# A change to a kernel

A Trainium2 kernel in Tile. Each change is traced through the code before it is run; then its result is given, and at the end why.

## The inputs

From the reference program:

~~~python
kernel_name = 'mk_adj_preln_d2_adj_64_eb52b3'
_drawn_inputs = setup_inputs
def setup_inputs(seed: int = 0):
    np.random.seed(seed)
    _w = jnp.asarray
    def _rec_inputs():
        import jax
        import jax.numpy as jnp
        _gk = jax.random.key(seed)
        x = -0.006082 + 1.001 * jax.random.normal(jax.random.fold_in(_gk, 1), (128, 128, 64), jnp.float32)
        _a = jax.random.bernoulli(jax.random.fold_in(_gk, 2), 0.0625, (128, 128, 128))
        _a = jnp.logical_or(_a, jnp.swapaxes(_a, -1, -2))
        _a = jnp.logical_or(_a, jnp.eye(128, dtype=bool))
        _af = _a.astype(jnp.float32)
        _af = _af * jax.random.uniform(jax.random.fold_in(_gk, 3), (128, 128, 128), jnp.float32, 0.05, 4.42607)
        adj = _af
        return x, adj
    x, adj = _rec_inputs()
    def _L0_gnn_setup():
        import jax, jax.numpy as jnp
        import numpy as np
        key = jax.random.key(seed)
        ks = jax.random.split(key, 6)
        B, N, F, H, O = (2, 512, 64, 192, 64)
        x = jax.random.normal(ks[0], (B, N, F), dtype=jnp.float32)
        adj = jax.random.normal(ks[1], (B, N, N), dtype=jnp.float32)
        W1 = jax.random.normal(ks[2], (2 * F, H), dtype=jnp.float32) * (1.0 / np.sqrt(2 * F))
        b1 = jax.random.normal(ks[3], (H,), dtype=jnp.float32) * 0.02
        W2 = jax.random.normal(ks[4], (H, O), dtype=jnp.float32) * (1.0 / np.sqrt(H))
        b2 = jax.random.normal(ks[5], (O,), dtype=jnp.float32) * 0.02
        return {'x': x, 'adj': adj, 'W1': W1, 'b1': b1, 'W2': W2, 'b2': b2}
    _L0_gnn_all = _L0_gnn_setup()
    _L0_gnn_in = {k: v for k, v in _L0_gnn_all.items() if k in ('W1', 'b1', 'W2', 'b2', )}
    del _L0_gnn_all
    def _L1_gnn_setup():
        import jax, jax.numpy as jnp
        import numpy as np
        B, N, F_IN, F_OUT = (32, 2048, 64, 64)
        key = jax.random.key(seed)
        k1, k2, k3 = jax.random.split(key, 3)
        vertices = jax.random.normal(k1, (B, N, F_IN), dtype=jnp.float32)
        g_mat = jax.random.uniform(k2, (B, N, N), dtype=jnp.float32)
        W = jax.random.normal(k3, (F_OUT, F_IN), dtype=jnp.float32) * (1.0 / np.sqrt(F_IN))
        return {'vertices': vertices, 'g_mat': g_mat, 'W': W}
    _L1_gnn_all = _L1_gnn_setup()
    _L1_gnn_in = {k: v for k, v in _L1_gnn_all.items() if k in ('W', )}
    del _L1_gnn_all
    return {
        "x": x,
        "adj": adj,
        "L0_gnn_W1": _L0_gnn_in["W1"],
        "L0_gnn_b1": _L0_gnn_in["b1"],
        "L0_gnn_W2": _L0_gnn_in["W2"],
        "L0_gnn_b2": _L0_gnn_in["b2"],
        "L1_gnn_W": _L1_gnn_in["W"],
    }
def setup_inputs(seed=0):
    import zlib
    import numpy as np
    out = dict(_drawn_inputs(seed))
    spreads = {}
    factors = {}
    for name, (base, spread) in spreads.items():
        noise = np.random.default_rng([zlib.crc32(name.encode()), seed]).standard_normal(out[name].shape)
        drawn = base * np.exp(spread * noise) if base else spread * noise
        out[name] = jnp.asarray(drawn.astype(out[name].dtype))
    for name, factor in factors.items():
        out[name] = (out[name] * factor).astype(out[name].dtype)
    return out
~~~

## The kernel

This version passes the check below.

~~~python
from contextlib import ExitStack
import concourse.bass as bass
import concourse.tile as tile
from concourse import mybir
from concourse.masks import make_identity
from concourse._compat import with_exitstack
F32 = mybir.dt.float32
BF16 = mybir.dt.bfloat16
I32 = mybir.dt.int32
AF = mybir.ActivationFunctionType
ALU = mybir.AluOpType
AX = mybir.AxisListType
PSUM = bass.MemoryType.PSUM
BIG = 128.0
def dense_path(tc, x, adj, W1, b1, W2, b2, W, out):
    nc = tc.nc
    B, N, F = x.shape
    H = W1.shape[1]
    O = W2.shape[1]
    P = 128
    HC = H // 2
    NJ = 4
    EPS = 1e-5
    with ExitStack() as ctx:
        const = ctx.enter_context(tc.tile_pool(name="dconst", bufs=1))
        work = ctx.enter_context(tc.tile_pool(name="dwork", bufs=2))
        ps = ctx.enter_context(tc.tile_pool(name="dps", bufs=2, space=PSUM))
        ident = const.tile([P, P], F32, tag="dident", name="dident")
        make_identity(nc, ident)
        eps = const.tile([P, 1], F32, tag="deps", name="deps")
        nc.gpsimd.memset(eps, EPS)
        wa = const.tile([F, H], F32, tag="dwa", name="dwa")
        wb = const.tile([F, H], F32, tag="dwb", name="dwb")
        w2 = const.tile([HC, 2, O], F32, tag="dw2", name="dw2")
        b1c = const.tile([HC, 2], F32, tag="db1", name="db1")
        b2s = const.tile([P, O], F32, tag="db2", name="db2")
        wl = const.tile([O, F], F32, tag="dwl", name="dwl")
        wlt = const.tile([F, O], F32, tag="dwlt", name="dwlt")
        nc.sync.dma_start(wa, W1[0:F, :])
        nc.sync.dma_start(wb, W1[F : 2 * F, :])
        nc.sync.dma_start(w2, W2.rearrange("(c h) o -> h c o", h=HC))
        nc.sync.dma_start(b1c, b1.rearrange("(c h) -> h c", h=HC))
        nc.sync.dma_start(b2s, b2.unsqueeze(0).to_broadcast([P, O]))
        nc.sync.dma_start(wl, W)
        pw = ps.tile([F, O], F32, tag="dsm", name="dpw")
        nc.tensor.transpose(pw, wl, ident[0:O, 0:O])
        nc.vector.tensor_copy(wlt, pw)
        def norm(src, tag):
            sm = work.tile([P, 1], F32, tag="dsmm", name=f"dsm{tag}")
            nc.vector.tensor_reduce(sm, src, AX.X, ALU.add)
            mean = work.tile([P, 1], F32, tag="dmean", name=f"dmean{tag}")
            nc.vector.tensor_scalar(mean, sm, 1.0 / F, None, ALU.mult)
            xc = work.tile([P, F], F32, tag="dxc", name=f"dxc{tag}")
            nc.vector.tensor_scalar(xc, src, mean, None, ALU.subtract)
            sq = work.tile([P, F], F32, tag="dsq", name=f"dsq{tag}")
            nc.vector.tensor_tensor(sq, xc, xc, ALU.mult)
            vs = work.tile([P, 1], F32, tag="dvs", name=f"dvs{tag}")
            nc.vector.tensor_reduce(vs, sq, AX.X, ALU.add)
            sd = work.tile([P, 1], F32, tag="dsd", name=f"dsd{tag}")
            nc.scalar.activation(sd, vs, AF.Sqrt, bias=eps, scale=1.0 / F)
            rs = work.tile([P, 1], F32, tag="drs", name=f"drs{tag}")
            nc.vector.reciprocal(rs, sd)
            h = work.tile([P, F], F32, tag=f"dh{tag}", name=f"dh{tag}")
            nc.vector.tensor_scalar(h, xc, rs, 0.0, ALU.mult, ALU.max)
            return h
        with tc.For_i(0, B, 1) as b:
            xt = work.tile([P, F], F32, tag="dx", name="dx")
            nc.sync.dma_start(xt, x[bass.ds(b, 1)].rearrange("b n f -> n (b f)"))
            at = work.tile([P, N], F32, tag="dadj", name="dadj")
            nc.sync.dma_start(at, adj[bass.ds(b, 1)].rearrange("b j k -> j (b k)"))
            mask = work.tile([P, N], F32, tag="dmask", name="dmask")
            nc.vector.tensor_scalar(mask, at, 0.0, None, ALU.is_gt)
            h = norm(xt, "a")
            pt = ps.tile([P, P], F32, tag="dsm", name="dpt")
            nc.tensor.transpose(pt[0:F, :], h, ident)
            hT = work.tile([F, N], F32, tag="dhT", name="dhT")
            nc.vector.tensor_copy(hT, pt[0:F, :])
            pt2 = ps.tile([P, P], F32, tag="dsm", name="dpt2")
            nc.tensor.transpose(pt2, at, ident)
            aT = work.tile([P, N], F32, tag="daT", name="daT")
            nc.vector.tensor_copy(aT, pt2)
            mT = work.tile([P, N], F32, tag="dmT", name="dmT")
            nc.vector.tensor_scalar(mT, aT, 0.0, None, ALU.is_gt)
            Aq, Cq, hm = [], [], []
            for c in range(2):
                hs = slice(c * HC, (c + 1) * HC)
                pa = ps.tile([P, P], F32, tag="dsm", name=f"dpa{c}")
                nc.tensor.matmul(pa[0:HC, :], wa[:, hs], hT, start=True, stop=False)
                nc.tensor.matmul(pa[0:HC, :], wb[:, hs], hT, start=False, stop=True)
                a = work.tile([HC, N], F32, tag=f"dA{c}", name=f"dA{c}")
                nc.vector.tensor_scalar(a, pa[0:HC, :], b1c[:, c : c + 1], None, ALU.add)
                pc = ps.tile([P, P], F32, tag="dsm", name=f"dpc{c}")
                nc.tensor.matmul(pc[0:HC, :], wb[:, hs], hT, start=True, stop=True)
                cc = work.tile([HC, N], F32, tag=f"dC{c}", name=f"dC{c}")
                nc.vector.tensor_copy(cc, pc[0:HC, :])
                Aq.append(a)
                Cq.append(cc)
                hm.append(work.tile([HC, N], F32, tag=f"dhm{c}", name=f"dhm{c}"))
            for jb in range(N // NJ):
                mk = ps.tile([HC, NJ, N], F32, tag="dmk", name=f"dmk{jb}")
                for i in range(NJ):
                    j = jb * NJ + i
                    nc.tensor.matmul(
                        mk[:, i, :],
                        ident[:, j : j + 1].to_broadcast([P, HC]),
                        mask,
                        start=True,
                        stop=True,
                    )
                js = slice(jb * NJ, (jb + 1) * NJ)
                for c in range(2):
                    t = work.tile([HC, NJ, N], F32, tag="dt", name=f"dt{jb}_{c}")
                    nc.vector.tensor_tensor(
                        t,
                        Aq[c][:, js].unsqueeze(2).to_broadcast([HC, NJ, N]),
                        Cq[c].unsqueeze(1).to_broadcast([HC, NJ, N]),
                        ALU.subtract,
                    )
                    tf = t.rearrange("p j k -> p (j k)")
                    nc.vector.scalar_tensor_tensor(
                        tf, tf, 0.0, mk.rearrange("p j k -> p (j k)"), ALU.max, ALU.mult
                    )
                    nc.vector.tensor_reduce(hm[c][:, js], t, AX.X, ALU.add)
            py = ps.tile([P, O], F32, tag="dy", name="dpy")
            for c in range(2):
                nc.tensor.matmul(py, hm[c], w2[:, c, :], start=c == 0, stop=False)
            nc.tensor.matmul(py, mT, b2s, start=False, stop=True)
            x1 = work.tile([P, F], F32, tag="dx1", name="dx1")
            nc.vector.tensor_tensor(x1, py, xt, ALU.add)
            h2 = norm(x1, "b")
            pg = ps.tile([P, P], F32, tag="dsm", name="dpg")
            nc.tensor.matmul(pg[0:F, :], h2, aT, start=True, stop=True)
            ag = work.tile([F, N], F32, tag="dag", name="dag")
            nc.vector.tensor_copy(ag, pg[0:F, :])
            po = ps.tile([P, O], F32, tag="dy", name="dpo")
            nc.tensor.matmul(po, ag, wlt, start=True, stop=True)
            ot = work.tile([P, O], F32, tag="dot", name="dot")
            nc.vector.tensor_tensor(ot, po, x1, ALU.add)
            nc.sync.dma_start(out[bass.ds(b, 1)].rearrange("b n o -> n (b o)"), ot)
@with_exitstack
def kernel_body(
    ctx: ExitStack,
    tc: tile.TileContext,
    x: bass.AP,
    adj: bass.AP,
    W1: bass.AP,
    b1: bass.AP,
    W2: bass.AP,
    b2: bass.AP,
    W: bass.AP,
    out: bass.AP,
):
    nc = tc.nc
    def mm(*args, **kw):
        return tc.keep_in_program_order(nc.tensor.matmul(*args, **kw))
    def tp(*args, **kw):
        return tc.keep_in_program_order(nc.tensor.transpose(*args, **kw))
    class Engine:
        held = True
        def __init__(self, engine):
            self.engine = engine
        def __getattr__(self, name):
            f = getattr(self.engine, name)
            def call(*args, **kw):
                ins = f(*args, **kw)
                return tc.keep_in_program_order(ins) if Engine.held else ins
            return call
    vec, act, pool, sp = (Engine(e) for e in (nc.vector, nc.scalar, nc.gpsimd, nc.sync))
    B, N, F = x.shape
    H = W1.shape[1]
    O = W2.shape[1]
    P = 128
    G = 4
    NG = B // G
    D = 6
    E = 128
    Q = 4
    QN = N // Q
    JH = 64
    ND = D * JH
    C0 = 128
    C1 = H - C0
    K3 = 3 * QN
    EPS = 1e-5
    assert N == P and F == 64 and O == F and C1 == 64 and B == NG * G
    flag = ctx.enter_context(tc.tile_pool(name="flag", bufs=1))
    ovf = flag.tile([P, G], F32, tag="ovf", name="ovf")
    vec.memset(ovf, 0.0)
    ovi = flag.tile([1, 1], I32, tag="ovi", name="ovi")
    with ExitStack() as main:
        const = main.enter_context(tc.tile_pool(name="const", bufs=1))
        loads = main.enter_context(tc.tile_pool(name="loads", bufs=2))
        grp = main.enter_context(tc.tile_pool(name="grp", bufs=2))
        one = main.enter_context(tc.tile_pool(name="one", bufs=1))
        tmp = main.enter_context(tc.tile_pool(name="tmp", bufs=2))
        ps_g = main.enter_context(tc.tile_pool(name="ps_g", bufs=3, space=PSUM))
        ps_m = main.enter_context(tc.tile_pool(name="ps_m", bufs=2, space=PSUM))
        def gtile(name):
            return ps_g.tile([P, 2, 512], F32, tag="g", name=name)
        def mtile(name):
            return ps_m.tile([P, 512], F32, tag="m", name=name)
        eps = const.tile([P, 1], F32, tag="eps", name="eps")
        pool.memset(eps, EPS)
        first = const.tile([P, 1], F32, tag="first", name="first")
        act.activation(first, eps, AF.Sqrt)
        w2bd = const.tile([P, 2, O], F32, tag="w2bd", name="w2bd")
        wl1 = const.tile([P, P], F32, tag="wl1", name="wl1")
        ident = const.tile([P, P], F32, tag="ident", name="ident")
        make_identity(nc, ident)
        ones = const.tile([P, P], F32, tag="ones", name="ones")
        pool.memset(ones, 1.0)
        oneb = const.tile([P, P], BF16, tag="oneb", name="oneb")
        vec.memset(oneb, 1.0)
        negb = const.tile([P, 1], BF16, tag="negb", name="negb")
        vec.memset(negb, -1.0)
        id64 = const.tile([P, 4], F32, tag="id64", name="id64")
        vec.tensor_tensor(id64, ident[:, 0:4], ident[:, F : F + 4], ALU.add)
        upper = const.tile([P, P], F32, tag="upper", name="upper")
        pool.affine_select(
            upper, ones, pattern=[[1, P]], base=0, channel_multiplier=-1,
            compare_op=ALU.is_gt, fill=0.0,
        )
        trib = const.tile([P, P], BF16, tag="trib", name="trib")
        vec.scalar_tensor_tensor(trib, ident, BIG, upper, ALU.mult, ALU.add)
        triq = const.tile([P, P], BF16, tag="triq", name="triq")
        vec.memset(triq, 0.0)
        for q in range(Q):
            s = slice(q * QN, (q + 1) * QN)
            vec.tensor_scalar(triq[s, s], trib[s, s], -1.0, None, ALU.mult)
        triq3 = tmp.tile([P, Q, 3, QN], BF16, tag="u0", name="triq3", bufs=1)
        for part in range(3):
            vec.tensor_copy(
                triq3[:, :, part], triq.rearrange("p (q j) -> p q j", q=Q)
            )
        pool.memset(w2bd, 0.0)
        pool.memset(wl1, 0.0)
        iov = const.tile([P, E], F32, tag="iov", name="iov")
        pool.iota(
            iov, pattern=[[1, E]], base=0, channel_multiplier=0,
            allow_small_or_imprecise_dtypes=True,
        )
        identb = const.tile([P, P], BF16, tag="identb", name="identb")
        id32 = const.tile([P, QN], F32, tag="id32", name="id32")
        id3 = const.tile([P, QN], BF16, tag="id3", name="id3")
        upb = const.tile([P, P], BF16, tag="upb", name="upb")
        ioe = const.tile([P, E], F32, tag="ioe", name="ioe")
        def constants():
            vec.tensor_scalar(ioe, iov, BIG, None, ALU.add)
            vec.tensor_reduce(
                id32, ident.rearrange("p (q j) -> p j q", q=Q), AX.X, ALU.add
            )
            vec.tensor_copy(id3, id32)
        def constants2():
            vec.tensor_copy(identb, ident)
            vec.tensor_copy(upb, upper)
        w1 = const.tile([P, 2, H], F32, tag="w1", name="w1")
        w2a = const.tile([C0, O], F32, tag="w2a", name="w2a")
        w2h = const.tile([C0, O], F32, tag="w2h", name="w2h")
        wl1t = const.tile([P, P], F32, tag="wl1t", name="wl1t")
        b2s = const.tile([P, O], F32, tag="b2s", name="b2s")
        b1c = const.tile([P, 1], F32, tag="b1c", name="b1c")
        bias = const.tile([P, H + O], F32, tag="bias", name="bias")
        wp = const.tile([P, 2 * H + O], F32, tag="wp", name="wp")
        wab = wp[:, H : 2 * H]
        biasp = const.tile([P, H + O], BF16, tag="biasp", name="biasp")
        def weight_loads():
            act.dma_start(w2a, W2[0:C0, :])
            act.dma_start(b1c, b1[0:C0].unsqueeze(1))
            act.dma_start(bias[:, 0:H], b1.unsqueeze(0).to_broadcast([P, H]))
            act.dma_start(b2s, b2.unsqueeze(0).to_broadcast([P, O]))
            for p in range(2):
                s = slice(p * F, (p + 1) * F)
                sp.dma_start(w1[s], W1.rearrange("(t f) h -> f t h", t=2))
        def weight_loads2():
            for p in range(2):
                s = slice(p * F, (p + 1) * F)
                sp.dma_start(w2bd[s, p, :], W2[C0:H, :])
                sp.dma_start(wl1[s, s], W)
        b1x = tmp.tile([P, P], F32, tag="qj", name="b1x", bufs=1)
        wT = one.tile([P, P], F32, tag="wT", name="wT")
        def weights_a():
            vec.tensor_scalar(w2h, w2a, 0.5, None, ALU.mult)
            vec.tensor_copy(b1x, b1c.to_broadcast([P, P]))
        def weights_b():
            pbw = gtile("pbw")
            mm(pbw[:, 0, 0:O], b1x, w2h, start=True, stop=True)
            vec.tensor_tensor(wab, w1[:, 0], w1[:, 1], ALU.add)
            tp(pbw[:, 1, 0:P], wab[:, 0:C0], ident)
            vec.tensor_scalar(wp[:, 0:H], w1[:, 1], -1.0, None, ALU.mult)
            vec.tensor_copy(wT, pbw[:, 1, 0:P])
            return pbw
        def weights_b2(pbw):
            pc = mtile("pc")
            mm(pc[:, 0:O], wT, w2h, start=True, stop=True)
            vec.tensor_copy(wp[:, 2 * H : 2 * H + O], pc[:, 0:O])
            vec.tensor_tensor(bias[:, H : H + O], pbw[:, 0, 0:O], b2s, ALU.add)
        left = [bias]
        def weights_c(i):
            pt = one.tile([P, H + O], BF16, tag=f"bp{i}", name=f"bp{i}")
            vec.tensor_copy(pt, left[i])
            if i == 0:
                vec.tensor_scalar(biasp, pt, id64[:, i : i + 1], None, ALU.mult)
            else:
                vec.scalar_tensor_tensor(
                    biasp, pt, id64[:, i : i + 1], biasp, ALU.mult, ALU.add
                )
            if i < 2:
                left.append(one.tile([P, H + O], F32, tag=f"br{i}", name=f"br{i}"))
                vec.tensor_tensor(left[i + 1], left[i], pt, ALU.subtract)
        def weights_d():
            pl = mtile("pl")
            tp(pl[:, 0:P], wl1, ident)
            vec.tensor_copy(wl1t, pl[:, 0:P])
        groups: dict[int, dict] = {}
        def bc(t, n, axis):
            shape = list(t.shape)
            shape.insert(axis, n)
            return t.unsqueeze(axis).to_broadcast(shape)
        def norm_a(src, u):
            st = tmp.tile([P, G, 6], F32, tag="st", name=f"st{u}")
            mv = tmp.tile([P, G, 2], F32, tag="mv", name=f"mv{u}")
            for b in range(G):
                vec.bn_stats(st[:, b, :], src[:, b, :])
            for b in range(G):
                vec.bn_aggr(mv[:, b, :], st[:, b, :])
            return mv
        def norm_s(mv, u):
            sd = tmp.tile([P, G], F32, tag="sd", name=f"sd{u}")
            sq = act.activation(sd, mv[:, :, 1], AF.Sqrt, bias=eps)
            if u == "a1":
                tc.keep_in_program_order(sq)
            rs = tmp.tile([P, G], F32, tag="rs", name=f"rs{u}")
            vec.reciprocal(rs, sd)
            mr = tmp.tile([P, G], F32, tag="mr", name=f"mr{u}")
            vec.scalar_tensor_tensor(mr, mv[:, :, 0], -1.0, rs, ALU.mult, ALU.mult)
            return rs, mr
        def norm_b(src, mv, to, u, scales=None):
            rs, mr = scales or norm_s(mv, u)
            for b in range(G):
                act.activation(
                    to(b), src[:, b, :], AF.Relu, bias=mr[:, b : b + 1], scale=rs[:, b : b + 1]
                )
        def load(g):
            d = groups[g] = {}
            d["x"] = loads.tile([P, G, F], F32, tag="x", name=f"x{g}", bufs=3)
            sp.dma_start(d["x"], x[g * G : (g + 1) * G].rearrange("b n f -> n b f"))
            d["adj"] = loads.tile([P, G, N], F32, tag="adj", name=f"adj{g}")
            sp.dma_start(d["adj"], adj[g * G : (g + 1) * G].rearrange("b j k -> j b k"))
        def keep_busy(tile, n):
            for _ in range(n):
                mm(tile, oneb, bc(oneb, 4, 1), start=True, stop=True, skip_group_check=True)
        def pre_adj(g, busy=0):
            d = groups[g]
            pt = mtile(f"pt{g}")
            keep_busy(pt, busy)
            for b in range(G):
                tp(pt[:, b * N : (b + 1) * N], d["adj"][:, b, :], ident)
            d["adjT"] = grp.tile([P, G, N], F32, tag="adjT", name=f"adjT{g}", bufs=3)
            if g == 0:
                pre_norm(0)
            act.activation(
                d["adjT"].rearrange("k b j -> k (b j)"), pt, AF.Copy
            )
            if g < 2:
                return
            pre_mask(g)
        def pre_mask(g):
            d = groups[g]
            d["maskT"] = grp.tile([P, G, N], BF16, tag="maskT", name=f"maskT{g}", bufs=3)
            vec.tensor_scalar(d["maskT"], d["adjT"], 0.0, -1.0, ALU.is_gt, ALU.mult)
            if "mv" not in d:
                d["mv"] = norm_a(d["x"], f"a{g}")
        def pre_norm(g):
            d = groups[g]
            d["h"] = tmp.tile([P, 2, 2, F], F32, tag="h", name=f"h{g}", bufs=1)
            norm_b(d["x"], d["mv"], lambda b: d["h"][:, b % 2, b // 2, :], f"a{g}", d.get("scales"))
        def pre_rank(g, busy=0):
            d = groups[g]
            pq = mtile(f"pq{g}")
            keep_busy(pq, busy)
            mm(
                pq, triq, d["maskT"].rearrange("k b j -> k (b j)"), start=True, stop=True
            )
            d["qs"] = grp.tile([P, G, N], BF16, tag="qs", name=f"qs{g}")
            qf = d["qs"].rearrange("k b j -> k (b j)")
            act.activation(qf, pq, AF.Copy)
            d["ov"] = grp.tile([P, G, N], BF16, tag="ov", name=f"ov{g}")
            vec.tensor_scalar(d["ov"], d["qs"], float(D) + BIG, None, ALU.is_ge)
        def pre_slots(g, first, last):
            d = groups[g]
            if first == 0:
                d["S"] = one.tile([P, D, G * N], BF16, tag="S", name=f"S{g}")
            for i in range(first, last):
                vec.tensor_scalar(
                    d["S"][:, i], d["qs"].rearrange("k b j -> k (b j)"),
                    float(i) + BIG, None, ALU.is_equal,
                )
            if last < D:
                return
            d["S3"] = grp.tile([K3, Q, D, G * N], BF16, tag="S3", name=f"S3{g}")
            for q in range(Q):
                for part in range(3):
                    sp.dma_start(
                        d["S3"][part * QN : (part + 1) * QN, q],
                        d["S"][q * QN : (q + 1) * QN],
                    )
        def first_ranks(g, qp):
            d = groups[g]
            pk = gtile(f"pk{g}_{qp}")
            if qp == 0:
                d["q3"] = tmp.tile([K3, Q, G * N], BF16, tag="T", name=f"q3{g}", bufs=3)
            for i in range(2):
                q = 2 * qp + i
                mm(
                    pk[0:K3, i], triq3[:, q].rearrange("k t j -> k (t j)"),
                    d["maskT"].rearrange("k b j -> k (b j)"), start=True, stop=True,
                )
            act.activation(d["q3"][:, 2 * qp : 2 * qp + 2], pk[0:K3], AF.Copy)
        def first_slots(g, q):
            d = groups[g]
            if "S3" not in d:
                d["S3"] = grp.tile([K3, Q, D, G * N], BF16, tag="S3", name=f"S3{g}")
            for i in range(D):
                vec.tensor_scalar(
                    d["S3"][:, q, i], d["q3"][:, q], float(i) + BIG, None, ALU.is_equal
                )
        def pre_hT(g):
            d = groups[g]
            ph = mtile(f"ph{g}")
            for r in range(2):
                tp(
                    ph[:, r * N : (r + 1) * N],
                    d["h"][:, r].rearrange("n p f -> n (p f)"),
                    ident,
                )
            d["hT"] = tmp.tile([P, 2, N], F32, tag="hT", name=f"hT{g}", bufs=1)
            act.activation(
                d["hT"].rearrange("p r n -> p (r n)"), ph[:, 0 : 2 * N], AF.Copy
            )
        def pre_count(g, busy=0):
            d = groups[g]
            pd = mtile(f"pd{g}")
            keep_busy(pd, busy)
            for b in range(G):
                mm(
                    pd[:, b : b + 1], d["maskT"][:, b, :], negb, start=True, stop=True
                )
                mm(
                    pd[:, G + b : G + b + 1], d["ov"][:, b, :], oneb[:, 0:1], start=True, stop=True
                )
            d["dn"] = grp.tile([P, 2, G], F32, tag="dn", name=f"dn{g}")
            vec.tensor_copy(d["dn"].rearrange("j t b -> j (t b)"), pd[:, 0 : 2 * G])
            d["ns"] = grp.tile([P, G], F32, tag="ns", name=f"ns{g}")
            vec.scalar_tensor_tensor(
                d["ns"], pd[:, G : 2 * G], float(Q * D), d["dn"][:, 0], ALU.add, ALU.subtract
            )
            d["half"] = tmp.tile([P, G], F32, tag="half", name=f"half{g}")
            vec.tensor_scalar(
                d["half"], pd[:, G : 2 * G], -0.5, 0.5, ALU.mult, ALU.add
            )
            d["nb"] = tmp.tile([P, G], BF16, tag="nb", name=f"nb{g}")
            vec.tensor_copy(d["nb"], pd[:, G : 2 * G])
        def pre_proj(g, r, between=None):
            d = groups[g]
            if r == 0:
                d["ca"] = grp.tile([P, 3, 2, G, H], BF16, tag="ca", name=f"ca{g}")
                d["z"] = grp.tile([P, G, C0], F32, tag="z", name=f"z{g}")
                d["z1"] = grp.tile([P, 2, 2, C1], F32, tag="z1", name=f"z1{g}")
                d["e"] = grp.tile([P, G, O], F32, tag="e", name=f"e{g}", bufs=3)
            pp = gtile(f"pp{g}_{r}")
            for p in range(2):
                s = slice(p * F, (p + 1) * F)
                mm(
                    pp[:, p, 0 : 2 * H + O], d["hT"][s, r], wp[s, :],
                    start=True, stop=False, skip_group_check=True,
                )
            if between:
                between()
            for p in range(2):
                s = slice(p * F, (p + 1) * F)
                mm(
                    pp[:, p, H : 2 * H + O], oneb[s, :], biasp[s, :],
                    start=False, stop=True, skip_group_check=True,
                )
            x = pp[:, :, 0 : 2 * H].rearrange("n p (t u) -> n p t u", t=2)
            parts = [
                d["ca"][:, i].rearrange("n t (p r) u -> n r p t u", p=2)[:, r] for i in range(3)
            ]
            act.activation(parts[0], x, AF.Copy)
            rest = tmp.tile([P, 2, 2, H], F32, tag="rest", name=f"rest{g}_{r}")
            def zs():
                for p in range(2):
                    b = 2 * p + r
                    for to, us, f in (
                        (d["z"][:, b], slice(0, C0), AF.Abs),
                        (d["z1"][:, r, p], slice(C0, H), AF.Relu),
                    ):
                        act.activation(to, x[:, p, 1, us], f, scale=d["ns"][:, b : b + 1])
            def es():
                for p in range(2):
                    b = 2 * p + r
                    act.activation(
                        d["e"][:, b], pp[:, p, 2 * H : 2 * H + O], AF.Copy,
                        scale=d["dn"][:, 0, b : b + 1],
                    )
            def second():
                act.activation(parts[1], rest, AF.Copy)
            def third(*engines):
                for t, engine in enumerate(engines):
                    engine.tensor_tensor(
                        parts[2][:, :, t], rest[:, :, t], parts[1][:, :, t], ALU.subtract
                    )
            def add_x():
                pool.tensor_tensor(d["e"], d["e"], d["x"], ALU.add)
            def residual():
                vec.tensor_tensor(rest, x, parts[0], ALU.subtract)
            if g == 0:
                return residual, zs, es, second, third, add_x
            zs()
            es()
            vec.tensor_tensor(rest, x, parts[0], ALU.subtract)
            second()
            third(pool, pool)
            if r == 1:
                add_x()
        def pre_stack(g):
            d = groups[g]
            d["k3"] = grp.tile([K3, Q, 2, G, H], BF16, tag="k3", name=f"k3{g}")
            order = [(part, q) for part in range(3) for q in range(Q)]
            if g == 0:
                order = [(part, q) for qp in range(2) for part in range(3) for q in (2 * qp, 2 * qp + 1)]
            for part, q in order:
                sp.dma_start(
                    d["k3"][part * QN : (part + 1) * QN, q],
                    d["ca"][q * QN : (q + 1) * QN, part],
                )
        def pre_edge_a(g):
            d = groups[g]
            pv = mtile(f"pv{g}")
            mm(pv[:, 0:G], upb, d["nb"], start=True, stop=True)
            mm(pv[:, G : 2 * G], oneb, d["nb"], start=True, stop=True)
            vec.tensor_tensor(ovf, ovf, pv[:, G : 2 * G], ALU.max)
            mid = tmp.tile([P, G], F32, tag="mid", name=f"mid{g}")
            vec.tensor_tensor(mid, d["half"], pv[:, 0:G], ALU.subtract)
            d["et"] = tmp.tile([P, G, E], F32, tag="et", name=f"et{g}", bufs=1)
            for b in range(G):
                act.activation(d["et"][:, b, :], iov, AF.Abs, bias=mid[:, b : b + 1])
        def pre_place(g):
            d = groups[g]
            pj = mtile(f"pj{g}")
            for b in range(G):
                mm(
                    pj[:, b * N : (b + 1) * N], d["ov"][:, b, :], trib,
                    start=b == 0, stop=False, skip_group_check=True,
                )
            mm(
                pj.rearrange("j (b k) -> j b k", b=G), upb, bc(d["nb"], N, 2),
                start=False, stop=True, skip_group_check=True,
            )
            d["qj"] = tmp.tile([P, G, N], BF16, tag="qj", name=f"qj{g}", bufs=1)
            act.activation(d["qj"].rearrange("j b k -> j (b k)"), pj, AF.Copy)
        def pre_edge_b(g):
            d = groups[g]
            for b in range(G):
                act.activation(
                    d["et"][:, b, :], d["et"][:, b, :], AF.Relu, bias=d["half"][:, b : b + 1]
                )
            d["R"] = grp.tile([P, G, E], BF16, tag="R", name=f"R{g}")
            act.activation(d["R"], d["et"], AF.Relu, bias=ones[:, 0:1], scale=-1.0)
        def pre_edge_c(g):
            d = groups[g]
            pr = mtile(f"prt{g}")
            for b in range(G):
                mm(
                    pr[:, b * N : (b + 1) * N], d["R"][:, b, :], identb, start=True, stop=True
                )
            d["RT"] = grp.tile([P, G, N], F32, tag="RT", name=f"RT{g}")
            act.activation(d["RT"].rearrange("e b j -> e (b j)"), pr, AF.Copy, scale=-1.0)
        def pre_edge_d(g):
            d = groups[g]
            pg = mtile(f"pgq{g}")
            for b in range(G):
                mm(
                    pg[:, b * E : (b + 1) * E], d["qj"][:, b, :], d["R"][:, b, :],
                    start=True, stop=True,
                )
            d["S2"] = grp.tile([P, G, E], BF16, tag="S2", name=f"S2{g}")
            vec.tensor_tensor(
                d["S2"], pg.rearrange("k (b e) -> k b e", b=G), bc(ioe, G, 1), ALU.is_equal
            )
        def edge_x(g, r):
            d = groups[g]
            if r == 0:
                d["X"] = grp.tile([P, G, H], F32, tag="X", name=f"X{g}", bufs=1)
            px = mtile(f"px{g}_{r}")
            for p in range(2):
                b = 2 * p + r
                for t, one_hot in enumerate(("S2", "R")):
                    for i in range(3):
                        mm(
                            px[:, p * H : (p + 1) * H], d[one_hot][:, b, :], d["ca"][:, i, t, b],
                            start=t + i == 0, stop=t + i == 3,
                        )
            pxv = px[:, 0 : 2 * H].rearrange("e (p u) -> e p u", p=2)
            act.activation(d["X"][:, r::2, 0:C0], pxv[:, :, 0:C0], AF.Abs)
            act.activation(d["X"][:, r::2, C0:H], pxv[:, :, C0:H], AF.Relu)
        def slot_sum(g):
            d = groups[g]
            d["hs"] = tmp.tile([P, G, N], F32, tag="hs", name=f"hs{g}", bufs=1)
            for p in range(2):
                bs = slice(2 * p, 2 * p + 2)
                pool.tensor_tensor(
                    d["hs"][:, bs], d["hm0"][:, 0, bs], d["hm0"][:, 1, bs], ALU.add
                )
        def edge_sum(g):
            d = groups[g]
            ph = mtile(f"pe0{g}")
            for b in range(G):
                o = ph[:, b * N : (b + 1) * N]
                mm(
                    o, d["z"][:, b], ident, start=True, stop=False, is_transpose=True,
                )
                mm(o, d["X"][:, b, 0:C0], d["RT"][:, b, :], start=False, stop=False)
                for i in range(3):
                    mm(
                        o, d["ca"][:, i, 0, b, 0:C0], d["maskT"][:, b, :],
                        start=False, stop=i == 2,
                    )
            d["u0"] = tmp.tile([P, G, N], F32, tag="u0", name=f"u0{g}", bufs=1)
            vec.tensor_tensor(
                d["u0"], d["hs"], ph.rearrange("h (b j) -> h b j", b=G), ALU.subtract
            )
        def edge_sum1(g):
            d = groups[g]
            ph = mtile(f"pe1{g}")
            for r in range(2):
                mm(
                    ph[:, r * N : (r + 1) * N], d["z1"][:, r].rearrange("j p u -> j (p u)"), ident,
                    start=r == 0, stop=False, is_transpose=True, skip_group_check=True,
                )
            for b in (0, 2, 1, 3):
                p, r = b // 2, b % 2
                mm(
                    ph[p * C1 : (p + 1) * C1, r * N : (r + 1) * N], d["X"][:, b, C0:H],
                    d["RT"][:, b, :], start=False, stop=True, skip_group_check=True,
                )
            d["u1"] = tmp.tile([P, 2, N], F32, tag="u1", name=f"u1{g}", bufs=1)
            vec.tensor_tensor(
                d["u1"], d["hm1"], ph[:, 0 : 2 * N].rearrange("h (r j) -> h r j", r=2), ALU.subtract
            )
        def post0(g):
            d = groups[g]
            py = mtile(f"py{g}")
            d["py"] = py
            for p in range(2):
                s = slice(p * O, (p + 1) * O)
                mm(
                    py[s, 0 : 2 * N], w2h,
                    d["u0"][:, 2 * p : 2 * p + 2].rearrange("h r j -> h (r j)"),
                    start=True, stop=False, skip_group_check=True,
                )
            w = w2bd.rearrange("h p o -> h (p o)")
            mm(
                py[:, 0 : 2 * N], w, d["u1"].rearrange("h r j -> h (r j)"),
                start=False, stop=True, skip_group_check=True,
            )
            d["ys"] = tmp.tile([P, 2, N], F32, tag="ys", name=f"ys{g}", bufs=1)
            act.activation(
                d["ys"].rearrange("p r j -> p (r j)"), py[:, 0 : 2 * N], AF.Copy
            )
        def post1(g):
            d = groups[g]
            pt = mtile(f"pty{g}")
            for r in range(2):
                tp(pt[:, r * N : (r + 1) * N], d["ys"][:, r], ident)
            d["x1"] = grp.tile([P, G, F], F32, tag="x1", name=f"x1{g}")
            vec.tensor_tensor(
                d["x1"].rearrange("j (p r) o -> j r p o", p=2),
                pt[:, 0 : 2 * N].rearrange("j (r p o) -> j r p o", r=2, p=2),
                d["e"].rearrange("j (p r) o -> j r p o", p=2),
                ALU.add,
            )
            d["mv"] = norm_a(d["x1"], f"b{g}")
        def post2(g):
            d = groups[g]
            d["h2"] = tmp.tile([P, G, F], F32, tag="h2", name=f"h2{g}", bufs=1)
            norm_b(d["x1"], d["mv"], lambda b: d["h2"][:, b, :], f"b{g}")
        def post3(g):
            d = groups[g]
            pg = mtile(f"pga{g}")
            for b in (0, 2, 1, 3):
                p, r = b // 2, b % 2
                mm(
                    pg[p * F : (p + 1) * F, r * N : (r + 1) * N], d["h2"][:, b], d["adjT"][:, b],
                    start=True, stop=True,
                )
            d["agg"] = tmp.tile([P, 2, N], F32, tag="agg", name=f"agg{g}", bufs=1)
            act.activation(
                d["agg"].rearrange("p r n -> p (r n)"), pg[:, 0 : 2 * N], AF.Copy
            )
        def post4(g):
            d = groups.pop(g)
            po = mtile(f"po{g}")
            por = po[:, 0 : G * O].rearrange("j (p r o) -> j r p o", p=2, r=2)
            for r in range(2):
                mm(por[:, r], d["agg"][:, r], wl1t, start=True, stop=True)
            ot = tmp.tile([P, G, O], F32, tag="ot", name=f"ot{g}", bufs=1)
            vec.tensor_tensor(
                ot, po[:, 0 : G * O].rearrange("j (b o) -> j b o", b=G), d["x1"], ALU.add
            )
            sp.dma_start(out[g * G : (g + 1) * G].rearrange("b n o -> n b o"), ot)
        class Job:
            def __init__(self, g, kind, b, jh, qp, busy):
                self.g, self.kind, self.b, self.jh, self.qp = g, kind, b, jh, qp
                self.gt = gtile(f"g{g}_{kind}_{b}_{jh}_{qp}")
                keep_busy(self.gt[:, 0], busy)
                if kind == 0:
                    self.parts = [(b, slice(0, C0), slice(0, P))]
                else:
                    self.parts = [
                        (2 * p + b, slice(C0, H), slice(p * C1, (p + 1) * C1)) for p in range(2)
                    ]
            def cols(self, rows, i):
                return self.gt[rows, i, 0:ND].rearrange("h (d j) -> h d j", d=D)
            def fill(self):
                d = groups[self.g]
                j0 = self.jh * JH
                for i in range(2):
                    q = 2 * self.qp + i
                    for b, us, rows in self.parts:
                        mm(
                            self.cols(rows, i), d["k3"][:, q, 0, b, us],
                            d["S3"][:, q, :, b * N + j0 : b * N + j0 + JH],
                            start=True, stop=False, skip_group_check=True,
                        )
                for w in range(2):
                    for i in range(2):
                        for b, us, rows in self.parts:
                            mm(
                                self.cols(rows, i)[:, :, w * QN : (w + 1) * QN],
                                d["k3"][:, 2 * self.jh + w, 1, b, us], bc(id3[0:K3, :], D, 1),
                                start=False, stop=w == 1, skip_group_check=True,
                            )
            def drain(self):
                g, b, jh, qp = self.g, self.b, self.jh, self.qp
                d = groups[g]
                js = slice(jh * JH, (jh + 1) * JH)
                if self.kind == 0:
                    if "hm0" not in d:
                        d["hm0"] = grp.tile([P, 2, G, N], F32, tag="hm0", name=f"hm0{g}")
                    vec.tensor_reduce(
                        d["hm0"][:, qp, b, js],
                        self.gt[:, :, 0:ND].rearrange("h i (d j) -> h j i d", d=D),
                        AX.XY, ALU.add, apply_absolute_value=True,
                    )
                    return
                key = f"T{b}_{jh}"
                if key not in d:
                    d[key] = tmp.tile([P, 2, 2 * D, JH], F32, tag="T", name=f"{key}_{g}", bufs=3)
                    d[key + "n"] = 0
                act.activation(
                    d[key][:, qp].rearrange("h (i d) j -> h i d j", i=2),
                    self.gt[:, :, 0:ND].rearrange("h i (d j) -> h i d j", d=D),
                    AF.Relu,
                )
                d[key + "n"] += 1
                t = d[key]
                for n in (D, D // 2):
                    pool.tensor_tensor(t[:, qp, 0:n], t[:, qp, 0:n], t[:, qp, n : 2 * n], ALU.add)
                if d[key + "n"] == 2:
                    if "hm1" not in d:
                        d["hm1"] = grp.tile([P, 2, N], F32, tag="hm1", name=f"hm1{g}")
                    n = D // 2
                    pool.tensor_tensor(t[:, 0, 0:n], t[:, 0, 0:n], t[:, 1, 0:n], ALU.add)
                    pool.tensor_tensor(t[:, 0, 0], t[:, 0, 0], t[:, 0, 1], ALU.add)
                    pool.tensor_tensor(d["hm1"][:, b, js], t[:, 0, 0], t[:, 0, 2], ALU.add)
        AHEAD = {
            0: (pre_adj,),
            1: (pre_rank,),
            2: (pre_norm, pre_hT, lambda g: pre_slots(g, 0, 3)),
            3: (lambda g: pre_slots(g, 3, D),),
            5: (pre_count,),
            7: (lambda g: pre_proj(g, 0),),
            9: (pre_edge_a,),
            12: (lambda g: pre_proj(g, 1), pre_stack,),
            19: (pre_edge_b,),
            20: (pre_place,),
            21: (pre_edge_c,),
            23: (pre_edge_d,),
        }
        OWN = {
            14: (lambda g: edge_x(g, 0),),
            15: (lambda g: edge_x(g, 1),),
        }
        BEHIND = {
            0: (slot_sum,),
            1: (edge_sum,),
            4: (edge_sum1,),
            8: (post0,),
            10: (post1,),
            15: (post2,),
            16: (post3,),
            19: (post4,),
        }
        AHEAD0 = {
            **AHEAD,
            1: (),
            2: (),
            3: (pre_rank, lambda g: pre_slots(g, 0, 3)),
            4: (pre_hT, lambda g: pre_slots(g, 3, D)),
            6: (pre_count,),
            5: (),
        }
        ORDER = []
        for r in range(2):
            for jh in range(2):
                ORDER += [(0, b, jh, qp) for b in (r, 2 + r) for qp in range(2)]
                ORDER += [(1, r, jh, qp) for qp in range(2)]
        T = len(ORDER)
        def pieces(table, t, g):
            if 0 <= g < NG:
                for f in table.get(t, ()):
                    if (f, g) not in early:
                        f(g)
        ORDER0 = []
        for jh in range(2):
            for qp in range(2):
                ORDER0 += [(0, b, jh, qp) for b in range(G)] + [(1, r, jh, qp) for r in range(2)]
        c0s = [a for a in ORDER if a[0] == 0]
        c1s = [a for a in ORDER if a[0] == 1]
        ORDERL = []
        for i in range(4):
            ORDERL += c0s[3 * i : 3 * i + 3] + c1s[2 * i : 2 * i + 2]
        ORDERL += c0s[12:]
        load(0)
        weight_loads()
        groups[0]["mv"] = norm_a(groups[0]["x"], "a0")
        constants2()
        groups[0]["scales"] = norm_s(groups[0]["mv"], "a0")
        weights_a()
        constants()
        pre_adj(0)
        pb = weights_b()
        load(1)
        weight_loads2()
        pre_hT(0)
        weights_b2(pb)
        pre_mask(0)
        for i in range(3):
            weights_c(i)
        steps = [pre_proj(0, 0, lambda: first_ranks(0, 0))]
        first_slots(0, 0)
        steps[0][0]()
        steps += [pre_proj(0, 1, lambda: pre_rank(0))]
        (residual, zs, es, second, third, add_x), (residual1, zs1, es1, second1, third1, _) = steps
        residual1()
        pre_count(0)
        second()
        second1()
        third(pool, pool)
        third1(vec, vec)
        pre_stack(0)
        first_slots(0, 1)
        pre_adj(1)
        pre_mask(1)
        keep_busy(mtile("keep"), 14)
        zs()
        es()
        zs1()
        es1()
        add_x()
        first_ranks(0, 1)
        first_slots(0, 2)
        pre_norm(1)
        first_slots(0, 3)
        Engine.held = False
        early = {(f, 1) for f in (pre_adj, pre_norm)}
        FIRST = {
            2: pre_edge_a, 4: pre_place, 6: lambda g: weights_d(), 7: pre_edge_b, 9: pre_edge_c, 11: pre_edge_d
        }
        for g in range(NG):
            if 0 < g < NG - 1:
                load(g + 1)
            order = ORDER0 if g == 0 else ORDERL if g == NG - 1 else ORDER
            for t, args in enumerate(order):
                job = Job(g, *args, busy=0)
                job.fill()
                job.drain()
                if g == 0 and t in FIRST:
                    FIRST[t](0)
                pieces(OWN, t, g)
                pieces(BEHIND, t, g - 1)
                pieces(AHEAD if g else AHEAD0, t, g + 1)
        for t in range(T):
            pieces(BEHIND, t, NG - 1)
        om = one.tile([P, 1], F32, tag="om", name="om")
        vec.tensor_reduce(om, ovf, AX.X, ALU.max)
        vec.tensor_scalar(ovi, om[0:1, :], float(E), None, ALU.is_gt)
    over = nc.values_load(ovi[0:1, 0:1], min_val=0, max_val=1)
    with tc.If(over > 0):
        dense_path(tc, x, adj, W1, b1, W2, b2, W, out)
_INS = ["x", "adj", "L0_gnn_W1", "L0_gnn_b1", "L0_gnn_W2", "L0_gnn_b2", "L1_gnn_W"]
_OUTS = [((128, 128, 64), "float32")]
def kernel(**inputs):
    import numpy as _np
    import concourse.bacc as _bacc
    import concourse.tile as _tile
    from concourse import mybir as _mybir
    from concourse.bass_utils import run_bass_kernel_spmd as _run
    nc = _bacc.Bacc("TRN2", target_bir_lowering=False, num_devices=1)
    arrays, args = {}, []
    for name in _INS:
        a = _np.ascontiguousarray(inputs[name])
        arrays[f"in_{name}_dram"] = a
        args.append(nc.dram_tensor(f"in_{name}_dram", a.shape, _mybir.dt.from_np(a.dtype), kind="ExternalInput").ap())
    for i, (shape, dtype) in enumerate(_OUTS):
        dt = _mybir.dt.from_np(_np.dtype(dtype))
        args.append(nc.dram_tensor(f"out_{i}_dram", shape, dt, kind="ExternalOutput").ap())
    with _tile.TileContext(nc) as tc:
        kernel_body(tc, *args)
    r = _run(nc, [arrays], core_ids=[0])
    got = tuple(r.results[0][f"out_{i}_dram"] for i in range(len(_OUTS)))
    return got[0]
~~~

## The check

Each version is built for the chip and then run in the instruction-level simulator with its race detector on. The run must end, and the outputs must be finite and agree with the reference within bounds. A version can fail by a data race, a semaphore race, a deadlock, NaN or inf, wrong values, a read of memory that it has not written, or a refusal by the build. The simulator fills memory that was never written with NaN and refuses most reads of bytes that still belong to an earlier tile. Tile gives a tile its slot at its first write; tiles of one tag take their slots in the order in which the code first writes them, while other ready work may be reordered; a deadlock over slots is found when the kernel is built.

## Change 1, to the kernel above

~~~diff
--- before.py
+++ after.py
@@ -709,6 +709,102 @@
                 ot, po[:, 0 : G * O].rearrange("j (b o) -> j b o", b=G), d["x1"], ALU.add
             )
             sp.dma_start(out[g * G : (g + 1) * G].rearrange("b n o -> n b o"), ot)
+        def last_sum(g, r):
+            d = groups[g]
+            ph = d[f"ph{r}"] = mtile(f"pe{g}_{r}")
+            for p in range(2):
+                b = 2 * p + r
+                o = ph[:, p * N : (p + 1) * N]
+                mm(o, d["z"][:, b], ident, start=True, stop=False, is_transpose=True)
+                mm(o, d["X"][:, b, 0:C0], d["RT"][:, b, :], start=False, stop=False)
+                for i in range(3):
+                    mm(
+                        o, d["ca"][:, i, 0, b, 0:C0], d["maskT"][:, b, :],
+                        start=False, stop=i == 2,
+                    )
+            o = ph[:, 2 * N : 3 * N]
+            mm(
+                o, d["z1"][:, r].rearrange("j p u -> j (p u)"), ident,
+                start=True, stop=False, is_transpose=True, skip_group_check=True,
+            )
+            for p in range(2):
+                b = 2 * p + r
+                mm(
+                    o[p * C1 : (p + 1) * C1], d["X"][:, b, C0:H], d["RT"][:, b, :],
+                    start=False, stop=True, skip_group_check=True,
+                )
+        def last_first(g, r):
+            d = groups[g]
+            d["uv"] = tmp.tile([P, G, N], F32, tag="u0", name=f"uv{r}", bufs=1)
+            for p in range(2):
+                vec.tensor_tensor(
+                    d["uv"][:, p], d["hm0"][:, 0, 2 * p + r],
+                    d[f"ph{r}"][:, p * N : (p + 1) * N], ALU.subtract,
+                )
+        def last_y(g, r):
+            d = groups[g]
+            u1 = tmp.tile([P, 2, N], F32, tag="u1", name=f"lu1{r}", bufs=1)[:, 0]
+            vec.tensor_tensor(u1, d["hm1"][:, r], d[f"ph{r}"][:, 2 * N : 3 * N], ALU.subtract)
+            u0 = d["uv"][:, 2:4]
+            vec.tensor_tensor(u0, d["uv"][:, 0:2], d["hm0"][:, 1, r::2], ALU.add)
+            py = mtile(f"py{g}_{r}")
+            mm(
+                py[:, 0:N], w2bd.rearrange("h p o -> h (p o)"), u1,
+                start=True, stop=False, skip_group_check=True,
+            )
+            for p in range(2):
+                mm(
+                    py[p * O : (p + 1) * O, 0:N], w2h, u0[:, p],
+                    start=False, stop=True, skip_group_check=True,
+                )
+            d["ys"] = tmp.tile([P, 2, N], F32, tag="ys", name=f"lys{r}", bufs=1)[:, 0]
+            act.activation(d["ys"], py[:, 0:N], AF.Copy)
+        def last_x1(g, r):
+            d = groups[g]
+            pt = mtile(f"pty{g}_{r}")
+            tp(pt[:, 0:N], d["ys"], ident)
+            x1 = d[f"x1{r}"] = grp.tile([P, G, F], F32, tag="x1", name=f"lx1{r}")[:, 0:2]
+            vec.tensor_tensor(
+                x1, pt[:, 0:N].rearrange("j (p o) -> j p o", p=2), d["e"][:, r::2], ALU.add
+            )
+            st = tmp.tile([P, G, 6], F32, tag="st", name=f"lst{r}")[:, 0:2]
+            mv = tmp.tile([P, G, 2], F32, tag="mv", name=f"lmv{r}")[:, 0:2]
+            for p in range(2):
+                vec.bn_stats(st[:, p, :], x1[:, p, :])
+            for p in range(2):
+                vec.bn_aggr(mv[:, p, :], st[:, p, :])
+            sd = tmp.tile([P, G], F32, tag="sd", name=f"lsd{r}")[:, 0:2]
+            act.activation(sd, mv[:, :, 1], AF.Sqrt, bias=eps)
+            rs = tmp.tile([P, G], F32, tag="rs", name=f"lrs{r}")[:, 0:2]
+            vec.reciprocal(rs, sd)
+            mr = tmp.tile([P, G], F32, tag="mr", name=f"lmr{r}")[:, 0:2]
+            vec.scalar_tensor_tensor(mr, mv[:, :, 0], -1.0, rs, ALU.mult, ALU.mult)
+            d["h2"] = tmp.tile([P, G, F], F32, tag="h2", name=f"lh2{r}", bufs=1)[:, 0:2]
+            for p in range(2):
+                act.activation(
+                    d["h2"][:, p], x1[:, p], AF.Relu, bias=mr[:, p : p + 1], scale=rs[:, p : p + 1]
+                )
+        def last_agg(g, r):
+            d = groups[g]
+            pg = mtile(f"pga{g}_{r}")
+            for p in range(2):
+                mm(
+                    pg[p * F : (p + 1) * F, 0:N], d["h2"][:, p], d["adjT"][:, 2 * p + r],
+                    start=True, stop=True,
+                )
+            d["agg"] = tmp.tile([P, 2, N], F32, tag="agg", name=f"lagg{r}", bufs=1)[:, 0]
+            act.activation(d["agg"], pg[:, 0:N], AF.Copy)
+        def last_out(g, r):
+            d = groups[g]
+            po = mtile(f"po{g}_{r}")
+            mm(po[:, 0 : 2 * O], d["agg"], wl1t, start=True, stop=True)
+            ot = tmp.tile([P, G, O], F32, tag="ot", name=f"lot{r}", bufs=1)[:, 0:2]
+            vec.tensor_tensor(
+                ot, po[:, 0 : 2 * O].rearrange("j (p o) -> j p o", p=2), d[f"x1{r}"], ALU.add
+            )
+            sp.dma_start(
+                out[g * G : (g + 1) * G].rearrange("(p r) n o -> r n p o", r=2)[r], ot
+            )
         class Job:
             def __init__(self, g, kind, b, jh, qp, busy):
                 self.g, self.kind, self.b, self.jh, self.qp = g, kind, b, jh, qp
@@ -829,9 +925,22 @@
         c0s = [a for a in ORDER if a[0] == 0]
         c1s = [a for a in ORDER if a[0] == 1]
         ORDERL = []
-        for i in range(4):
-            ORDERL += c0s[3 * i : 3 * i + 3] + c1s[2 * i : 2 * i + 2]
-        ORDERL += c0s[12:]
+        for r, runs in ((0, ((4, 2), (4, 2))), (1, ((2, 2), (2, 2), (4, 0)))):
+            r0s = [a for a in c0s if a[1] % 2 == r]
+            r1s = [a for a in c1s if a[1] == r]
+            for n0, n1 in runs:
+                ORDERL += r0s[:n0] + r1s[:n1]
+                r0s, r1s = r0s[n0:], r1s[n1:]
+        OWNL = {
+            9: (lambda g: edge_x(g, 0),),
+            11: (lambda g: edge_x(g, 1),),
+            12: (lambda g: last_sum(g, 0), lambda g: last_first(g, 0)),
+            13: (lambda g: last_y(g, 0),),
+            15: (lambda g: last_x1(g, 0),),
+            20: (lambda g: last_agg(g, 0),),
+            22: (lambda g: last_out(g, 0), lambda g: last_sum(g, 1)),
+            23: (lambda g: last_first(g, 1),),
+        }
         load(0)
         weight_loads()
         groups[0]["mv"] = norm_a(groups[0]["x"], "a0")
@@ -888,11 +997,11 @@
                 job.drain()
                 if g == 0 and t in FIRST:
                     FIRST[t](0)
-                pieces(OWN, t, g)
+                pieces(OWNL if g == NG - 1 else OWN, t, g)
                 pieces(BEHIND, t, g - 1)
                 pieces(AHEAD if g else AHEAD0, t, g + 1)
-        for t in range(T):
-            pieces(BEHIND, t, NG - 1)
+        for f in (last_y, last_x1, last_agg, last_out):
+            f(NG - 1, 1)
         om = one.tile([P, 1], F32, tag="om", name="om")
         vec.tensor_reduce(om, ovf, AX.X, ALU.max)
         vec.tensor_scalar(ovi, om[0:1, :], float(E), None, ALU.is_gt)
~~~

### Trace

1. The diff, hunk by hunk.
- Hunk 1 adds `last_sum`, `last_first`, `last_y`, `last_x1`, `last_agg` and `last_out`, a tail for group 31 run once per parity r (graphs b = 2p + r). It uses PSUM tag `m` (pool `ps_m`, 2 slots), the one-slot SBUF tags `u0`, `u1`, `ys`, `h2`, `agg`, `ot`, and the two-slot tags `x1`, `st`, `mv`, `sd`, `rs`, `mr`.
- Hunk 2 rebuilds `ORDERL` with r = 0 jobs first and adds the table `OWNL`.
- Hunk 3 uses `OWNL` for g = 31 and replaces the trailing `BEHIND` loop by four `last_*` calls with r = 1. No explicit semaphore is touched.

2. Job order, as (kind, b, jh, qp). For r = 0: t0–3 are kind 0 with b = 0, 2 and jh = 0; t4–5 are kind 1, jh = 0; t6–9 are kind 0, jh = 1; t10–11 are kind 1, jh = 1. For r = 1: kind 0 at t12–13, t16–17 and t20–23; kind 1 at t14–15 (jh = 0) and t18–19 (jh = 1). That is 16 + 8 = 24 jobs, each once.

3. Is `hm0` or `hm1` read before it is written? `last_first(31, 0)` at t12 reads `d["hm0"][:, 0, 2 * p + r]` for b = 0, 2, complete by t9. `last_y(31, 0)` at t13 reads `d["hm1"][:, r]`, whose halves are written at t5 and t11, and `d["hm0"][:, 1, r::2]`, complete at t9. For r = 1, `last_first` follows `job.drain()` of t23, and `hm1[:, 1]` is complete at t19. Every read has its writer earlier in the code.

4. `X`, one slot. `edge_x(31, 0)` moves to t9. The last reader of X30 is `edge_sum1(30)` at t4, so the slot is free. `X[:, 0::2]` is written at t9 and read at t12; `X[:, 1::2]` is written at t11 and read at t22.

5. PSUM accumulation in `last_sum`. `ph` is one bank of 512 fp32 columns; columns 0:128, 128:256 and 256:384 each open with `start=True`. The Trainium skill, PSUM — Partial Sum Buffer, states that such a matmul clears the written-bits of the whole bank on its quadrants but leaves the data, and that an fp32 transpose sets the bits on its own outputs. Group p = 0 ends at `stop=i == 2` before group p = 1 starts, and p = 1 ends before the `z1` transpose. The two 64-partition matmuls onto `o[p * C1 : (p + 1) * C1]` then add onto set bits. In `last_y`, the `w2bd` matmul with `start=True` covers 128 partitions of `py[:, 0:N]`, and the two `w2h` halves add onto it. No open group loses its bits.

6. Values and operands. `uv[:, 0:2]` is `hm0[:, 0]` minus `ph`; `uv[:, 2:4]` adds `hm0[:, 1]`, which equals the old `hs - ph`. The two ranges are disjoint. Each new vector instruction has at most one PSUM input, and no new instruction runs on GpSimd. The store `"(p r) n o -> r n p o"` with r = 2 gives b = 2p + r, matching `d["e"][:, r::2]` and `d["adjT"][:, 2 * p + r]`.

7. Interleaving with group 30. Inside each t the code runs `pieces(OWNL ...)` and then `pieces(BEHIND, t, g - 1)`. First writes of tag `m` in code order: pe030 (t1), pe130 (t4), py30 (t8), px31_0 (t9), pty30 (t10), px31_1 (t11), pe31_0 (t12), py31_0 (t13), pty31_0 (t15), pga30 (t16), po30 (t19), pga31_0 (t20), po31_0 and pe31_1 (t22), py31_1, pty31_1, pga31_1 and po31_1 (tail). pe31_0 is last read by the `u1` subtraction at t13, and pe31_1 is held from t22 to the tail while po31_0 frees the other slot for py31_1. Two slots suffice by count.

8. One-slot tags, write then last read.
- `u0`: u030 t1 → t8; uv0 t12 → t13; uv1 t23 → tail.
- `u1`: u130 t4 → t8; lu10 t13 → t13; lu11 in the tail.
- `ys`: ys30 t8 → t10; lys0 t13 → t15; lys1 in the tail.
- `agg`: agg30 t16 → t19; lagg0 t20 → t22.
- `ot`: ot30 at t19, lot0 at t22, each freed by its own store.
In code order these lifetimes do not overlap. `h2` remains.

9. `h2`, `bufs=1`. At t15, `15: (lambda g: last_x1(g, 0),)` runs first and writes `d["h2"] = tmp.tile([P, G, F], F32, tag="h2", name=f"lh2{r}", bufs=1)[:, 0:2]`, so lh20 takes the only slot. Next in the same t15, `15: (post2,)` for group 30 writes `tmp.tile([P, G, F], F32, tag="h2", name=f"h2{g}", bufs=1)`, that is h230. Tiles of one tag are first written in code order, so h230 comes second and needs lh20 released. Can lh20 be released without h230? Its only readers are the matmuls `mm(pg[p * F : (p + 1) * F, 0:N], d["h2"][:, p], ...)` of `last_agg(31, 0)` at t20, and these are the first writes of pga31_0. pga31_0 follows pga30 in tag `m`. The first write of pga30 is the `post3(30)` matmul at t16, which reads `d["h2"][:, b]` of group 30, h230.

10. The chain closes on itself: the h230 write needs the release of lh20; that needs the `last_agg` matmuls; those come after the `post3(30)` matmuls; those need h230. The middle link is held twice. One hold is the first-write order of tag `m`. The other is `tc.keep_in_program_order(nc.tensor.matmul(...))` in `mm`, which does not consult `Engine.held` and so stays in force after `Engine.held = False`. Reordering other ready work cannot break it. Step 7's count of slots therefore does not mean that the `m` sequence advances past pty31_0.

11. Two-slot tags at t15. `x1`: x130 lives t10 → t19, and lx10 takes the slot freed by `post4(29)`; lx11 takes x130's slot after t19. `mv`: mvb30 lives until `post2(30)`, and lmv0 takes the slot of mva31, freed by `pre_norm(31)` in the previous group. `sd`, `rs`, `mr`: the `l…0` tiles and the b30 tiles take one slot each. `st` is freed by its own `bn_aggr`. None of these adds a wait cycle.

12. Space and removed work. The new tiles reuse existing tags at their existing shapes, so SBUF and PSUM totals do not grow. The removed `BEHIND` calls for group 31 take `hs31`, `u031` and their readers away together, and both parities of `out[124:128]` are still stored.

13. Weighing. Reads, accumulation flags, indices and space trace clean. The one fault found is the slot cycle over `h2` between `last_x1(31, 0)` and `post2(30)`/`post3(30)`, fixed by code order and present on every schedule. It is a deadlock over slots, which is found at build, before any simulated fault could be met. The forecast is a deadlock reported when the kernel is built.

Verdict before the run: it deadlocks (chance of passing: 3 in 100).

### Result

The version deadlocked.

~~~text
DeadlockException: Deadlock detected!
Tile h230_17920 (needed by I-17927, InstActivation from kernel.py::165) is waiting for a slot of tag 'h2' of pool 'tmp' (bufs=1); all of that tag's slots are held by lh20_17917.
If the tiles on a line above must be live at the same time, raise bufs= for their tag or give some of them another tag.
  line 1028, in kernel: with _tile.TileContext(nc) as tc:
~~~

## Trying a fix

Steps 9 and 10 found this fault. The message's waiting tile h230_17920 is `post2(30)`'s, and holder lh20_17917 is `last_x1(31, 0)`'s, placed before it at t15 on tag `h2`, `bufs=1`. The repair must write lh20 after group 30's last `h2` use at t16.

~~~diff
--- before.py
+++ after.py
@@ -937,5 +937,5 @@
             12: (lambda g: last_sum(g, 0), lambda g: last_first(g, 0)),
             13: (lambda g: last_y(g, 0),),
-            15: (lambda g: last_x1(g, 0),),
+            17: (lambda g: last_x1(g, 0),),
             20: (lambda g: last_agg(g, 0),),
             22: (lambda g: last_out(g, 0), lambda g: last_sum(g, 1)),
~~~

At t17 lh20 follows h230's write at t15 and its last reader, `post3(30)`, at t16, and `last_agg(31, 0)` still comes later at t20. Tag `m` now runs pga30, pty31_0, po30, each drained by its own stage, so two slots suffice. lys0 lives until t17 without a rival; `mv`, `sd`, `rs` and `mr` follow group 30. No space is added. The remaining risk is a fault that the build deadlock hid in the new accumulations. Chance of passing: 90 in 100.

The patched version passed the check.

The run confirms that moving `last_x1(31, 0)` to t17 removes the slot cycle and that the split tail passes whole; it was not run on a chip. The patch cures the fault and gives up only the t15 placement, two jobs earlier. "The repair must write lh20 after group 30's last `h2` use" is too strong: a second slot or a tag of its own for the `last_x1` tile would also break the cycle, though neither was run.

## Why change 1 failed

The check's rule decides the case: tiles of one tag are first written in code order, so a `bufs=1` tag needs each tile's release to be reachable without a later tile of that tag. Before the change, each `post2` tile was read by its own `post3` before the next group's `post2`. No other function wrote `h2`, so no reader stood behind a later tile's reader.

On a chip. The build stops while the instructions are being ordered, so no program exists and nothing reaches a chip.

The trace in hindsight. Steps 9 and 10 decided it, and they hold. One clause of step 11 does not hold: it gives lmv0 the slot of mva31, but it skips mvb29, which `post1(29)` writes and `post2(29)` reads between mva31 and mvb30, so the code does not support that assignment. The step's conclusion for `mv` stands, since only mvb30 is live when lmv0 is written and the tag has two slots. The patched version keeps the `last_*` functions, and its pass bears out the conclusions of steps 3 to 6 on reads, written-bits and values as far as the check reaches. It does not show which of step 10's two holds the builder counted, nor does it test the two-slot tags of step 11 with `last_x1(31, 0)` at t15. The trace named no second fault, and the run showed none.

To carry over. When a change adds or moves a writer of a `bufs=1` tag in an interleaved schedule, list first write and last read of each tile in code order, including the order of calls within one step. Check that no tile's release depends, through data, a held program order or the slots of another tag, on an instruction that needs a later tile of that tag.
